# A change to a kernel

A Trainium2 kernel in raw Bass. Each change is traced through the code before it is run; then its result is given, and at the end why.

## The inputs

From the reference program:

~~~python
kernel_name = 'mk_adj_preln_d1_adj_r2_a637f5'
_drawn_inputs = setup_inputs
def setup_inputs(seed: int=0):
    np.random.seed(seed)
    _w = jnp.asarray
    def _rec_inputs():
        import jax
        import jax.numpy as jnp
        _gk = jax.random.key(seed)
        x = -0.0005207 + 1.001 * jax.random.normal(jax.random.fold_in(_gk, 1), (4096, 256), jnp.float32)
        _a = jax.random.bernoulli(jax.random.fold_in(_gk, 2), 0.00390625, (4096, 4096))
        _af = _a.astype(jnp.float32)
        adj = _af
        return (x, adj)
    x, adj = _rec_inputs()
    def _L0_gnn_setup():
        import jax, jax.numpy as jnp
        import numpy as np
        N = 2048
        INPUT_DIM = 256
        KEY_DIM = 64
        OUT_DIM = 256
        N_HEADS = 8
        IDENTITY_BIAS = 0.01
        MASK_VAL = 1e+16
        def _xavier(key, shape, gain=np.sqrt(2.0)):
            std = gain * np.sqrt(2.0 / (shape[-2] + shape[-1]))
            return jax.random.normal(key, shape, dtype=jnp.float32) * np.float32(std)
        key = jax.random.key(seed)
        kx, ka, kk, kq, kv, ko = jax.random.split(key, 6)
        node_matrix = jax.random.normal(kx, (N, INPUT_DIM), dtype=jnp.float32)
        adjacency_matrix = jax.random.bernoulli(ka, 0.01, (N, N)).astype(jnp.float32)
        Wks = _xavier(kk, (N_HEADS, INPUT_DIM, KEY_DIM))
        Wqs = _xavier(kq, (N_HEADS, INPUT_DIM, KEY_DIM))
        Wvs = _xavier(kv, (N_HEADS, INPUT_DIM, KEY_DIM))
        Wo = _xavier(ko, (N_HEADS, KEY_DIM, OUT_DIM))
        return {'node_matrix': node_matrix, 'adjacency_matrix': adjacency_matrix, 'Wks': Wks, 'Wqs': Wqs, 'Wvs': Wvs, 'Wo': Wo}
    _L0_gnn_all = _L0_gnn_setup()
    _L0_gnn_in = {k: v for k, v in _L0_gnn_all.items() if k in ('Wks', 'Wqs', 'Wvs', 'Wo')}
    del _L0_gnn_all
    return {'x': x, 'adj': adj, 'L0_gnn_Wks': _L0_gnn_in['Wks'], 'L0_gnn_Wqs': _L0_gnn_in['Wqs'], 'L0_gnn_Wvs': _L0_gnn_in['Wvs'], 'L0_gnn_Wo': _L0_gnn_in['Wo']}
def setup_inputs(seed=0):
    import zlib
    import numpy as np
    out = dict(_drawn_inputs(seed))
    spreads = {}
    factors = {}
    for name, (base, spread) in spreads.items():
        noise = np.random.default_rng([zlib.crc32(name.encode()), seed]).standard_normal(out[name].shape)
        drawn = base * np.exp(spread * noise) if base else spread * noise
        out[name] = jnp.asarray(drawn.astype(out[name].dtype))
    for name, factor in factors.items():
        out[name] = (out[name] * factor).astype(out[name].dtype)
    return out
~~~

## The kernel

This version passes the check below.

~~~python
from contextlib import ExitStack
import concourse.bass as bass
from concourse import mybir
from concourse.alu_op_type import AluOpType as ALU
ACT = mybir.ActivationFunctionType
AX_X = mybir.AxisListType.X
F32 = mybir.dt.float32
F32R = mybir.dt.float32r
BF16 = mybir.dt.bfloat16
N, D, HEADS, KD = 4096, 256, 8, 64
P = 128
DC = D // P
GROUP = 4
GROUPS = HEADS // GROUP
QT = 2
QW = QT * P
PAIRS = N // QW
STEPS = PAIRS * GROUP
MT = N // P
SLOT = 1024
SPT = N // SLOT
SLOTS = QT * SPT
LATE = 16
LC = N - LATE * P
TS = (MT - LATE) // 2
QUAD = P // 32
HALVES = 2
SP_MOVES = [[((j - d) % QUAD, j) for j in range(2 * half, 2 * half + 2) for d in (1, 3)] for half in range(HALVES)]
POOL_MOVES = [[((j - d) % QUAD, j) for j in range(2 * half, 2 * half + 2) for d in (0, 2)] for half in range(HALVES)]
MOVED = 16 * len(SP_MOVES[0])
OWN_EVERY = SLOT // QW
RING = 4
BANK = 512
CH = 512
CR = CH // P
NC = N // CH
XB = 4
EARLY = NC // 2
ADJ_BEHIND = (NC - 3, NC - 1)
EPS = 1e-5
SCALE = float(KD) ** -0.5
IDENTITY_BIAS = 0.01
MASK_VAL = 1e16
LOWEST = -3.0e38
PIECES = [(LC, N), (0, SLOT), (SLOT, LC)]
NE = len(PIECES)
START = 1
PT_START = 2
def count(i, h, per, extra):
    return i * (GROUP * per) + (h * per + extra)
def staged_in(j):
    return divmod(j - SPT, HALVES)
def ring_used(s):
    if s >= RING:
        return s - RING + 1 + RING
    return [b for b in range(TS) if b % RING == s][-1] + 1 - TS + RING
def wait_apart(engine, sem, value, passed):
    engine.wait_ge(sem, value)
    engine.sem_inc(passed, 1)
def group_programs(nc, sem, g, before, x, hT, adj, bias, Wk, Wq, Wv, Wo, base, result, t):
    (K2, V, S, B, PT, QH, QL, hq, wq, wq_first, wo, O, Oodd, RB, acc, res, ident, notI, diag, mx, negm, sums, den, rden,
     stats, mv, rstd, half, xb, hc, wk, wv, psS, psT, psO, psP, rden_scratch, ones_set, consts) = t
    norm = g == 0
    if not norm:
        late_used_before, late_moved_before, late_sent_before, slot_masked_before, projected_before, o_summed_before, head_added_before, bias_kept_before, pt_free_before, project_before, next_w_before, next_h_before = before
    heads = slice(g * GROUP, (g + 1) * GROUP)
    x_v = x.rearrange("(n r p) d -> n p r d", p=P, r=CR)
    psK = [[psS[pair][:, b * BANK:(b + 1) * BANK] for b in range(2)] for pair in range(GROUP // 2)]
    psV = [psO, psP]
    x_in = [sem(f"x_in{g}{b}") for b in range(XB)] if norm else []
    h_out = [sem(f"h_out{g}{b}") for b in range(XB)] if norm else []
    h_in = [] if norm else next_h_before + [sem(f"h_in{g}{n}") for n in range(EARLY, NC)]
    next_w = sem(f"next_w{g}") if g + 1 < GROUPS else None
    next_h = [sem(f"next_h{g}{n}") for n in range(EARLY)] if g + 1 < GROUPS else []
    (w_in, wv_in, wqf_in, wq_in, wo_in, half_set, stat1, aggr, var_ready, rstd_ready, normed, x_transposed, h_ready, k_proj, v_proj, k_hi, k_lo,
     v_act, v_dve) = (sem(f"{s}{g}") for s in (
         "w_in", "wv_in", "wqf_in", "wq_in", "wo_in", "half_set", "stat1", "aggr", "var_ready", "rstd_ready", "normed", "x_transposed", "h_ready",
         "k_proj", "v_proj", "k_hi", "k_lo", "v_act", "v_dve"))
    hq_in, base_in, stored = sem(f"hq_in{g}"), sem(f"base_in{g}"), sem(f"stored{g}")
    dve_passed, pool_passed = sem(f"dve_passed{g}"), sem(f"pool_passed{g}")
    late_moved = [[sem(f"late_moved{g}{q}{half}") for half in range(HALVES)] for q in range(QT)]
    late_sent = [[sem(f"late_sent{g}{q}{half}") for half in range(HALVES)] for q in range(QT)]
    adj_in = [[sem(f"adj_in{g}{q}{k}") for k in range(SPT)] for q in range(QT)]
    bias_kept = [sem(f"bias_kept{g}{q}") for q in range(QT)]
    res_free = sem(f"res_free{g}")
    (bias_conv, bias_ready, q_proj, q_hi, q_lo, scores_ready, slot_masked, row_ready, probs_ready,
     transposed, pt_act, pt_free, o_ready, projected, summed, den_ready, head_added,
     late_transposed, late_used, odd_copied, o_summed, rden_stored, rden_in) = (
        sem(f"{s}{g}") for s in (
            "bias_conv", "bias_ready", "q_proj", "q_hi", "q_lo", "scores_ready", "slot_masked", "row_ready",
            "probs_ready", "transposed", "pt_act", "pt_free", "o_ready", "projected", "summed", "den_ready",
            "head_added", "late_transposed", "late_used", "odd_copied", "o_summed",
            "rden_stored", "rden_in"))
    def wait_taken(engine, i, h, s):
        engine.wait_ge(pt_act, count(i, h, TS, s + 1 + PT_START))
    def T1(h):
        return S[:, (h + 1) % 2, 1, N - QT * LATE * P:N].rearrange("p (q n) -> p q n", q=QT)
    def last_step(i, h):
        return (i, h - 1) if h else (i - 1, GROUP - 1)
    def late_blocks(h, q, qi, qj):
        part = LATE * 32
        return (T1(h)[qi * 32:(qi + 1) * 32, q, qj * part:(qj + 1) * part],
                S[qj * 32:(qj + 1) * 32, h % 2, q, LC + qi * part:LC + (qi + 1) * part])
    def steps(engine, body):
        for h in range(GROUP):
            body(0, h, True, True, h > 0)
        with engine.Fori(1, PAIRS - 1) as i:
            for h in range(GROUP):
                body(i, h, True, True, True)
        for h in range(GROUP):
            body(PAIRS - 1, h, h + 1 < GROUP, h + 2 < GROUP, True)
    def project(pe, i, h):
        pe.wait_ge(o_ready, count(i, h, 1, 1 + START))
        pe.wait_ge(head_added, count(i, h, 1, START - 1))
        for q in range(QT):
            last = nc.tensor.matmul(psP[:, q * D:(q + 1) * D], O[:, q * P:(q + 1) * P], wo[:, h // 2, :], start=True, stop=True)
        last.then_inc(projected, 2)
    def sync_program(sp):
        def load_hq(i):
            sp.dma_start(hq[:, :, :], hT[:, :, bass.ds(i * QW, QW)]).then_inc(hq_in, 16)
        def load_x(n):
            sp.dma_start(xb[n % XB], x_v[n:n + 1, :, :, :].rearrange("a p r d -> p (a r) d")).then_inc(x_in[n % XB], 16)
        def load_h(n):
            sp.dma_start(hc[n], hT[:, :, n * CH:(n + 1) * CH]).then_inc(h_in[n], 16)
        def store_h(n):
            sp.wait_ge(h_ready, n + 1)
            sp.dma_start(hT[:, :, n * CH:(n + 1) * CH], hc[n]).then_inc(h_out[n % XB], 16)
        def load_weights(w, dst, arrived):
            for c in range(DC):
                sp.dma_start(dst[:, c, :].rearrange("p (h k) -> p h k", k=KD),
                             w[heads, c * P:(c + 1) * P, :].rearrange("h p k -> p h k")).then_inc(arrived, 16)
        def load_output_weights():
            Wo_v = Wo[heads, :, :].rearrange("(a e) k d -> e k a d", e=2)
            for e in range(2):
                sp.dma_start(wo[e * KD:(e + 1) * KD, :, :], Wo_v[e]).then_inc(wo_in, 16)
        def load_bias(i, q, k):
            rows = bias[bass.ds(i * QW + q * P, P), k * SLOT:(k + 1) * SLOT]
            sp.dma_start(B[:, q, k * SLOT:(k + 1) * SLOT], rows).then_inc(adj_in[q][k], 16)
        def next_bias(i, q, k):
            sp.wait_ge(slot_masked, count(i, 0, SLOTS, q * SPT + k + 1 - SLOTS))
            load_bias(i, q, k)
        def keep_bias(i, q):
            sp.wait_ge(bias_ready, i * SLOTS + SLOTS)
            sp.dma_start(bias[bass.ds(i * QW + q * P, P), :], B[:, q, :]).then_inc(bias_kept[q], 16)
        def first_rows():
            load_x(0)
            load_weights(Wk, wk, w_in)
            for n in range(1, XB):
                load_x(n)
            load_weights(Wv, wv, wv_in)
            load_weights(Wq, wq_first, wqf_in)
            load_output_weights()
            for n in range(NC):
                if n + XB < NC:
                    sp.wait_ge(x_transposed, n + 1)
                    load_x(n + XB)
                store_h(n)
                if n == 2:
                    sp.wait_ge(h_out[0], 16)
                    load_hq(0)
            for b in range(XB):
                sp.wait_ge(h_out[b], 16 * (NC // XB))
        def rows_again():
            sp.wait_ge(late_used_before, STEPS)
            sp.wait_ge(pt_free_before, RING + STEPS * TS)
            load_weights(Wv, wv, wv_in)
            for n in range(EARLY, NC):
                load_h(n)
            for q in range(QT):
                for half in range(HALVES):
                    sp.wait_ge(late_moved_before[q][half], MOVED * STEPS)
                    sp.wait_ge(late_sent_before[q][half], MOVED * STEPS)
            load_weights(Wq, wq_first, wqf_in)
            load_hq(0)
            sp.wait_ge(projected_before, STEPS + START)
            load_output_weights()
            for q in range(QT):
                sp.wait_ge(bias_kept_before[q], 16 * PAIRS)
                for k in range(SPT):
                    sp.wait_ge(slot_masked_before, SLOTS * STEPS + q * SPT + k + 1 - SLOTS)
                    load_bias(0, q, k)
        if norm:
            first_rows()
        else:
            rows_again()
        sp.wait_ge(k_proj, NC * (GROUP // 2))
        load_weights(Wq, wq, wq_in)
        sp.sem_inc(rden_stored, 16 * START)
        def move_late(i, h, q):
            sp.wait_ge(late_transposed, count(i, h, QT, q + 1))
            for half in range(HALVES):
                for qi, qj in SP_MOVES[half]:
                    src, dst = late_blocks(h, q, qi, qj)
                    sp.dma_start(dst, src).then_inc(late_moved[q][half], 16)
        def step(i, h, nxt, nxt2, prev):
            more = not (isinstance(i, int) and i == PAIRS - 1)
            bias_step = more and not norm and h == GROUP - 2
            move_late(i, h, 0)
            if bias_step:
                for k in range(2):
                    next_bias(i + 1, 0, k)
            move_late(i, h, 1)
            if bias_step:
                for k in range(2, SPT):
                    next_bias(i + 1, 0, k)
                for k in range(2):
                    next_bias(i + 1, 1, k)
            sp.wait_ge(den_ready, count(i, h, 1, 1))
            sp.dma_start(rden_scratch[h % 2], rden[:, :]).then_inc(rden_stored, 16)
            sp.wait_ge(rden_stored, count(i, h, 16, 16 + 16 * START))
            sp.wait_ge(o_ready, count(i, h, 1, START))
            sp.dma_start(RB[:, :], rden_scratch[h % 2].rearrange("p q -> (p q)").partition_broadcast(KD)).then_inc(rden_in, 16)
            if bias_step:
                for k in range(2, SPT):
                    next_bias(i + 1, 1, k)
            if norm and h < QT:
                keep_bias(i, h)
            if h == 1 and more:
                sp.wait_ge(q_proj, count(i, 4, 1, 0))
                load_hq(i + 1)
        steps(sp, step)
    def gpsimd_program(pool):
        def load_adj(i, q, k, first=False):
            if not first:
                if k == 0:
                    wait_apart(pool, bias_kept[q], i * 16, pool_passed)
                pool.wait_ge(slot_masked, count(i, 0, SLOTS, q * SPT + k + 1 - SLOTS))
            rows = adj[bass.ds(i * QW + q * P, P), k * SLOT:(k + 1) * SLOT]
            pool.dma_start(B[:, q, k * SLOT:(k + 1) * SLOT], rows).then_inc(adj_in[q][k], 16)
        def convert(i, q, k, own_slot):
            wait_apart(pool, adj_in[q][k], i * 16 + 16, pool_passed)
            part = B[:, q, k * SLOT:(k + 1) * SLOT]
            done = nc.gpsimd.tensor_scalar(part, part, -1.0, MASK_VAL / SCALE, ALU.add, ALU.mult)
            if k == own_slot:
                done.then_inc(bias_conv, 1)
                pool.wait_ge(bias_conv, i * QT + q + 1)
                own = B[:, q, bass.ds(i * QW + q * P, P)]
                done = nc.gpsimd.tensor_tensor(own, own, notI[:, :], ALU.mult)
            done.then_inc(bias_ready, 1)
        def move_late(i, h, q):
            wait_apart(pool, late_transposed, count(i, h, QT, q + 1), pool_passed)
            for half in range(HALVES):
                for qi, qj in POOL_MOVES[half]:
                    src, dst = late_blocks(h, q, qi, qj)
                    pool.dma_start(dst, src).then_inc(late_sent[q][half], 16)
        def load_base(i):
            pool.dma_start(acc[:, :, :], base[bass.ds(i * QW, QW), :].rearrange("(a p) d -> p a d", p=P)).then_inc(base_in, 16)
        def store(i):
            pool.wait_ge(head_added, count(i, GROUP - 1, 1, 1 + START))
            pool.dma_start(result[bass.ds(i * QW, QW), :].rearrange("(a p) d -> p a d", p=P), res[:, :, :]).then_inc(stored, 16)
        def inverse_deviation(n):
            pool.wait_ge(var_ready, n + 1)
            nc.gpsimd.tensor_tensor(rstd[:, n % XB, :], mv[:, n % XB, :, 1], half[:, :], ALU.pow).then_inc(rstd_ready, 1)
        def load_next_group():
            pool.wait_ge(late_used, STEPS - 1)
            for c in range(DC):
                pool.dma_start(wk[:, c, :].rearrange("p (h k) -> p h k", k=KD),
                               Wk[(g + 1) * GROUP:(g + 2) * GROUP, c * P:(c + 1) * P, :].rearrange("h p k -> p h k")).then_inc(next_w, 16)
            for n in range(EARLY):
                pool.dma_start(hc[n], hT[:, :, n * CH:(n + 1) * CH]).then_inc(next_h[n], 16)
        def constants():
            nc.gpsimd.memset(ident[:, :], 0.0).then_inc(ones_set, 1)
            nc.gpsimd.memset(notI[:, :], 1.0).then_inc(ones_set, 1)
            nc.gpsimd.memset(diag[:, :], 0.0).then_inc(ones_set, 1)
            pool.wait_ge(ones_set, 3)
            for m, fill in ((ident, 1.0), (notI, 0.0), (diag, IDENTITY_BIAS)):
                nc.gpsimd.affine_select(out=m[:, :], in_=m[:, :], compare_op=ALU.not_equal, fill=fill, base=0,
                                        pattern=[[-1, P]], channel_multiplier=1).then_inc(consts, 1)
            pool.wait_ge(consts, 3)
        pool.sem_inc(res_free, START)
        if norm:
            constants()
            pool.wait_ge(half_set, 1)
            for n in range(NC):
                inverse_deviation(n)
                if n in ADJ_BEHIND:
                    for k in range(SPT):
                        load_adj(0, ADJ_BEHIND.index(n), k, True)
            for q in range(QT):
                for k in range(SPT):
                    convert(0, q, k, 0)
        load_base(0)
        def step(i, h, more, prev, own_slot):
            adj_step, adj_rest = more and norm and h == GROUP - 2, more and norm and h == GROUP - 1
            move_late(i, h, 0)
            if adj_step:
                for k in range(2):
                    load_adj(i + 1, 0, k)
            if adj_rest:
                for k in range(2):
                    convert(i + 1, 1, k, own_slot)
            move_late(i, h, 1)
            if adj_step:
                for k in range(2, SPT):
                    load_adj(i + 1, 0, k)
                for k in range(2):
                    load_adj(i + 1, 1, k)
            if prev and h == 1:
                store(i - 1)
                load_base(i)
            if prev and h == 2:
                pool.wait_ge(stored, i * 16)
                pool.sem_inc(res_free, 1)
            if adj_step:
                for k in range(2):
                    convert(i + 1, 0, k, own_slot)
                for k in range(2, SPT):
                    load_adj(i + 1, 1, k)
                for k in range(2, SPT):
                    convert(i + 1, 0, k, own_slot)
            if adj_rest:
                for k in range(2, SPT):
                    convert(i + 1, 1, k, own_slot)
        for h in range(GROUP):
            step(0, h, True, False, 0)
        for own_slot in range(SPT):
            with pool.Fori(max(1, OWN_EVERY * own_slot - 1), OWN_EVERY * (own_slot + 1) - 1) as i:
                for h in range(GROUP):
                    step(i, h, True, True, own_slot)
        for h in range(GROUP):
            step(PAIRS - 1, h, False, True, 0)
        if g + 1 < GROUPS:
            load_next_group()
        store(PAIRS - 1)
        pool.wait_ge(stored, 16 * PAIRS)
    def tensor_program(pe):
        def transpose_x(n):
            pe.wait_ge(normed, n + 1)
            if n:
                pe.wait_ge(h_ready, n)
            for c in range(DC):
                for r in range(CR):
                    last = nc.tensor.transpose(psT[c][:, r * P:(r + 1) * P], xb[n % XB][:, r, c * P:(c + 1) * P], ident[:, :])
            last.then_inc(x_transposed, 1)
        def keys(n):
            if norm:
                pe.wait_ge(h_ready, n + 1)
            else:
                pe.wait_ge(h_in[n], 16)
                if n == 0:
                    pe.wait_ge(slot_masked_before, SLOTS * STEPS)
            for pair in range(GROUP // 2):
                if n >= 2:
                    pe.wait_ge(k_lo, (n - 2) * GROUP + 2 * (pair + 1))
                for c in range(DC):
                    last = nc.tensor.matmul(psK[pair][n % 2], wk[:, c, pair * P:(pair + 1) * P], hc[n][:, c, :],
                                            start=(c == 0), stop=(c == DC - 1))
                last.then_inc(k_proj, 1)
        def value_rows(n, halves=((0, v_act), (1, v_dve))):
            if n == 0:
                pe.wait_ge(wv_in, 16 * DC)
                if not norm:
                    pe.wait_ge(o_summed_before, STEPS + START)
                    pe.wait_ge(head_added_before, STEPS + START)
            for u, read in halves:
                if n:
                    pe.wait_ge(read, n)
                if n == EARLY and u == 1:
                    pe.wait_ge(q_lo, 2)
                for a in range(2):
                    m = 2 * u + a
                    for c in range(DC):
                        last = nc.tensor.matmul(psV[u][:, a * 256:(a + 1) * 256], hc[n][:, c, m * P:(m + 1) * P],
                                                wv[:, c, :], start=(c == 0), stop=(c == DC - 1))
                last.then_inc(v_proj, 1)
        def query(i, h, wait_hq, free, weights=wq):
            if wait_hq:
                pe.wait_ge(hq_in, i * 16 + 16)
            pe.wait_ge(q_lo, count(i, h, 1, 0))
            if not free:
                pe.wait_ge(head_added, count(i, h, 1, START - 4))
            for c in range(DC):
                last = nc.tensor.matmul(psP[:, 0:QW], weights[:, c, h * KD:(h + 2) * KD], hq[:, c, :],
                                        start=(c == 0), stop=(c == DC - 1))
            last.then_inc(q_proj, 2)
        def scores(i, h, j, first=False):
            q, k = divmod(j, SPT)
            if j == 0:
                pe.wait_ge(q_hi, count(i, h, 1, 1))
                pe.wait_ge(q_lo, count(i, h, 1, 1))
            if not (first and j < 2):
                pe.wait_ge(slot_masked, count(i, h, SLOTS, j - 1))
            for part, hi in ((QH, True), (QL, False)):
                for b in range(SLOT // BANK):
                    col = k * SLOT + b * BANK
                    last = nc.tensor.matmul(psS[j % 2][:, b * BANK:(b + 1) * BANK], part[:, h, q * P:(q + 1) * P],
                                            K2[:, h, col:col + BANK], start=hi, stop=not hi)
            last.then_inc(scores_ready, 1)
        def transposes(i, h, s):
            for e, (first_key, _) in enumerate(PIECES):
                if first_key == 2 * s * P:
                    pe.wait_ge(probs_ready, count(i, h, QT * NE, NE + e + 1))
            wait_taken(pe, i, h, s - 2)
            for a in range(2):
                for q in range(QT):
                    col = (2 * s + a) * P
                    last = nc.tensor.transpose(psT[s % 2][:, a * QW + q * P:a * QW + (q + 1) * P],
                                               S[:, h % 2, q, col:col + P], ident[:, :])
            last.then_inc(transposed, 1)
        def values(i, h, s):
            wait_taken(pe, i, h, s)
            if s == 0:
                pe.wait_ge(o_summed, count(i, h, 1, START))
            for a in range(2):
                last = nc.tensor.matmul(psO[a * KD:(a + 1) * KD, 0:QW], V[:, 2 * s + a, h * KD:(h + 1) * KD],
                                        PT[:, s % RING, a * QW:(a + 1) * QW], start=(s == 0), stop=(s == TS - 1))
            last.then_inc(pt_free, 1)
        def values_late(i, h, tiles):
            if tiles[0] == 0:
                for q in range(QT):
                    for half in range(HALVES):
                        pe.wait_ge(late_moved[q][half], count(i, h, MOVED, MOVED))
                        pe.wait_ge(late_sent[q][half], count(i, h, MOVED, MOVED))
            PTL = S[:, h % 2, :, LC:N].rearrange("p q (i m a) -> p m q i a", i=QUAD, a=32)
            for m in tiles:
                half_ = m % 2
                last = nc.tensor.matmul(psO[half_ * KD:(half_ + 1) * KD, 0:QW], V[:, MT - LATE + m, h * KD:(h + 1) * KD],
                                        PTL[:, m, :, :, :], start=False, stop=False)
            if tiles[-1] == LATE - 1:
                last.then_inc(late_used, 1)
        def step(i, h, nxt, nxt2, prev):
            i1, h1 = (i, h + 1) if h + 1 < GROUP else (i + 1, 0)
            i2, h2 = (i, h + 2) if h + 2 < GROUP else (i + 1, h + 2 - GROUP)
            for s in range(4):
                transposes(i, h, s)
                if nxt:
                    scores(i1, h1, 2 + s)
                if s == 1 and isinstance(i, int) and i == h == 0:
                    pe.wait_ge(v_dve, NC)
                if s == 1 and nxt2 and h % 2 == 0:
                    query(i2, h2, h2 == 0, isinstance(i, int) and i == 0 and h == 0)
            if isinstance(i, int) and i == h == 0:
                pe.wait_ge(v_act, NC)
            for s in range(4):
                values(i, h, s)
            for s in range(4, 6):
                transposes(i, h, s)
                if nxt:
                    scores(i1, h1, 2 + s)
            transposes(i, h, 6)
            transposes(i, h, 7)
            if nxt2:
                scores(i2, h2, 0)
            if prev and h % 2 == 0:
                if nxt2:
                    pe.wait_ge(q_lo, count(i2, h2, 1, 2))
                project(pe, *last_step(i, h))
            if nxt2:
                scores(i2, h2, 1)
            values_late(i, h, range(LATE))
            for s in range(4, TS):
                values(i, h, s)
        pe.sem_inc(pt_free, RING)
        pe.sem_inc(projected, START)
        if norm:
            pe.wait_ge(consts, 3)
            transpose_x(0)
            transpose_x(1)
        if norm:
            pe.wait_ge(w_in, 16 * DC)
        else:
            pe.wait_ge(next_w_before, 16 * DC)
        for n in range(NC):
            keys(n)
            if n == 0 and not norm:
                project_before(pe)
            if norm and n + 2 < NC:
                transpose_x(n + 2)
            if 0 < n <= EARLY:
                value_rows(n - 1)
            if n == EARLY + 1:
                pe.wait_ge(wqf_in, 16 * DC)
                pe.wait_ge(v_dve, EARLY)
                query(0, 0, True, True, wq_first)
        value_rows(EARLY, ((0, v_act),))
        pe.wait_ge(k_lo, NC * GROUP - GROUP // 2)
        scores(0, 0, 0, True)
        pe.wait_ge(k_lo, NC * GROUP)
        scores(0, 0, 1, True)
        value_rows(EARLY, ((1, v_dve),))
        for n in range(1, 3):
            scores(0, 0, 2 * n, True)
            scores(0, 0, 2 * n + 1, True)
            value_rows(EARLY + n)
        scores(0, 0, 6, True)
        scores(0, 0, 7, True)
        scores(0, 1, 0)
        scores(0, 1, 1)
        value_rows(EARLY + 3)
        pe.wait_ge(wo_in, 16 * 2)
        pe.wait_ge(wq_in, 16 * DC)
        steps(pe, step)
        if g == GROUPS - 1:
            project(pe, PAIRS - 1, GROUP - 1)
    def scalar_program(act):
        def relu(n):
            act.wait_ge(x_transposed, n + 1)
            for c in range(DC):
                last = nc.scalar.activation(hc[n][:, c, :], psT[c][:, :], ACT.Relu)
            last.then_inc(h_ready, 1)
        def keys_hi(n):
            for h in range(GROUP):
                act.wait_ge(k_proj, n * (GROUP // 2) + h // 2 + 1)
                rows = slice(h % 2 * KD, (h % 2 + 1) * KD)
                nc.scalar.activation(K2[0:KD, h, n * CH:(n + 1) * CH], psK[h // 2][n % 2][rows, :], ACT.Copy).then_inc(k_hi, 1)
        def value_rows(n):
            act.wait_ge(v_proj, 2 * n + 1)
            nc.scalar.activation(V[:, n * CR:n * CR + 2, :], psV[0][:, :].rearrange("p (a n) -> p a n", a=2),
                                 ACT.Copy).then_inc(v_act, 1)
        def query_hi(i, h):
            act.wait_ge(q_proj, count(i, h, 1, 2))
            for e in range(2):
                for half_ in range(2):
                    last = nc.scalar.activation(QH[half_ * KD:(half_ + 1) * KD, h + e, :], psP[e * KD:(e + 1) * KD, 0:QW],
                                                ACT.Copy)
            last.then_inc(q_hi, 2)
        def exps(i, h, q, e):
            if e == 0:
                act.wait_ge(row_ready, count(i, h, QT, q + 1))
            part = S[:, h % 2, q, PIECES[e][0]:PIECES[e][1]]
            nc.scalar.activation(part, part, ACT.Exp, bias=negm[:, h % 2, q:q + 1],
                                 accum_out=sums[:, h % 2, q, e:e + 1]).then_inc(probs_ready, 1)
        def take_slot(i, h, s):
            act.wait_ge(transposed, count(i, h, TS, s + 1))
            act.wait_ge(pt_free, count(i, h, TS, ring_used(s)))
            nc.scalar.activation(PT[:, s % RING, :], psT[s % 2][:, :], ACT.Copy).then_inc(pt_act, 1)
        def step(i, h, nxt, nxt2, prev):
            i1, h1 = (i, h + 1) if h + 1 < GROUP else (i + 1, 0)
            i2, h2 = (i, h + 2) if h + 2 < GROUP else (i + 1, h + 2 - GROUP)
            take_slot(i, h, 0)
            exps(i, h, 1, NE - 1)
            take_slot(i, h, 1)
            take_slot(i, h, 2)
            if nxt2 and h % 2 == 0:
                query_hi(i2, h2)
            take_slot(i, h, 3)
            if nxt:
                exps(i1, h1, 0, 0)
            take_slot(i, h, 4)
            if nxt:
                exps(i1, h1, 0, 1)
            take_slot(i, h, 5)
            if nxt:
                exps(i1, h1, 0, 2)
            take_slot(i, h, 6)
            take_slot(i, h, 7)
            if nxt:
                exps(i1, h1, 1, 0)
                exps(i1, h1, 1, 1)
            act.wait_ge(pt_free, count(i, h, TS, TS + RING))
            act.wait_ge(o_ready, count(i, h, 1, START))
            nc.scalar.activation(Oodd[:, :], psO[KD:2 * KD, 0:QW], ACT.Copy).then_inc(odd_copied, 1)
        if norm:
            relu(0)
            relu(1)
        for n in range(NC):
            keys_hi(n)
            if norm and n + 2 < NC:
                relu(n + 2)
            if 0 < n <= EARLY:
                value_rows(n - 1)
            if n == EARLY + 1:
                query_hi(0, 0)
        act.sem_inc(pt_act, PT_START)
        value_rows(EARLY)
        value_rows(EARLY + 1)
        exps(0, 0, 0, 0)
        exps(0, 0, 0, 1)
        value_rows(EARLY + 2)
        exps(0, 0, 0, 2)
        exps(0, 0, 1, 0)
        exps(0, 0, 1, 1)
        value_rows(EARLY + 3)
        steps(act, step)
    def vector_program(dve):
        def statistics(n):
            b = n % XB
            dve.wait_ge(x_in[b], 16 * (n // XB + 1))
            for r in range(CR):
                nc.vector.bn_stats(stats[:, b, r, :], xb[b][:, r, :]).then_inc(stat1, 1)
            dve.wait_ge(stat1, (n + 1) * CR)
            for r in range(CR):
                nc.vector.bn_aggr(mv[:, b, r, :], stats[:, b, r, :]).then_inc(aggr, 1)
            dve.wait_ge(aggr, (n + 1) * CR)
            nc.vector.tensor_scalar(mv[:, b, :, 1], mv[:, b, :, 1], EPS, None, ALU.add).then_inc(var_ready, 1)
        def normalise(n):
            b = n % XB
            dve.wait_ge(rstd_ready, n + 1)
            for r in range(CR):
                last = nc.vector.tensor_scalar(xb[b][:, r, :], xb[b][:, r, :], mv[:, b, r, 0:1],
                                               rstd[:, b, r:r + 1], ALU.subtract, ALU.mult)
            last.then_inc(normed, 1)
        def keys_lo(n):
            for h in range(GROUP):
                dve.wait_ge(k_hi, n * GROUP + h + 1)
                rows = slice(h % 2 * KD, (h % 2 + 1) * KD)
                cols = slice(n * CH, (n + 1) * CH)
                nc.vector.tensor_tensor(K2[KD:2 * KD, h, cols], psK[h // 2][n % 2][rows, :], K2.bitcast(F32)[0:KD, h, cols],
                                        ALU.subtract).then_inc(k_lo, 1)
        def value_rows(n):
            dve.wait_ge(v_proj, 2 * n + 2)
            nc.vector.tensor_copy(V[:, n * CR + 2:n * CR + 4, :],
                                  psV[1][:, :].rearrange("p (a n) -> p a n", a=2)).then_inc(v_dve, 1)
        def query_lo(i, h, e):
            dve.wait_ge(q_hi, count(i, h, 1, 2))
            for half_ in range(2):
                rows = slice(half_ * KD, (half_ + 1) * KD)
                last = nc.vector.tensor_tensor(QL[rows, h + e, :], psP[e * KD:(e + 1) * KD, 0:QW],
                                               QH.bitcast(F32)[rows, h + e, :], ALU.subtract)
            last.then_inc(q_lo, 1)
        def mask(i, h, j, first=False):
            q, k = divmod(j, SPT)
            if h == 0 and norm:
                dve.wait_ge(bias_ready, i * SLOTS + (j + 1))
            if h == 0 and not norm:
                dve.wait_ge(adj_in[q][k], i * 16 + 16)
            if not first and j >= SPT:
                tq, half = staged_in(j)
                dve.wait_ge(late_moved[tq][half], count(i, h, MOVED, 0))
                dve.wait_ge(late_sent[tq][half], count(i, h, MOVED, 0))
            wait_apart(dve, scores_ready, count(i, h, SLOTS, j + 1), dve_passed)
            part = S[:, h % 2, q, k * SLOT:(k + 1) * SLOT]
            nc.vector.tensor_tensor_reduce(out=part, in0=psS[j % 2][:, :], in1=B[:, q, k * SLOT:(k + 1) * SLOT],
                                           scale=SCALE, scalar=LOWEST, op0=ALU.add, op1=ALU.max,
                                           accum_out=mx[:, h % 2, q, k:k + 1]).then_inc(slot_masked, 1)
            if k == SPT - 1:
                dve.wait_ge(slot_masked, count(i, h, SLOTS, j + 1))
                own = S[:, h % 2, q, bass.ds(i * QW + q * P, P)]
                nc.vector.tensor_tensor(own, own, diag[:, :], ALU.add)
                nc.vector.tensor_reduce(negm[:, h % 2, q:q + 1], mx[:, h % 2, q, :], AX_X, ALU.max,
                                        negate=True).then_inc(row_ready, 1)
        def transpose_late(i, h, q, before):
            dve.wait_ge(probs_ready, count(i, h, QT * NE, q * NE + 1))
            if before:
                if q == 0:
                    dve.wait_ge(transposed, count(i, h, TS, 0))
                else:
                    dve.wait_ge(late_used, count(i, h, 1, 0))
            src = S[:, h % 2, q, LC:N].rearrange("p (n b) -> p n b", b=32)
            dst = T1(h)[:, q, :].rearrange("p (j m a) -> p m j a", j=QUAD, a=32)
            nc.vector.transpose(dst, src).then_inc(late_transposed, 1)
        def denominators(i, h):
            dve.wait_ge(probs_ready, count(i, h, QT * NE, QT * NE))
            nc.vector.tensor_reduce(den[:, :], sums[:, h % 2, :, :], AX_X, ALU.add).then_inc(summed, 1)
            dve.wait_ge(summed, count(i, h, 1, 1))
            dve.wait_ge(rden_stored, count(i, h, 16, 16 * START))
            nc.vector.reciprocal(rden[:, :], den[:, :]).then_inc(den_ready, 1)
        def sum_halves(i, h):
            dve.wait_ge(odd_copied, count(i, h, 1, 1))
            nc.vector.tensor_tensor(Oodd[:, :], psO[0:KD, 0:QW], Oodd[:, :], ALU.add).then_inc(o_summed, 1)
            dve.wait_ge(o_summed, count(i, h, 1, 1 + START))
            dve.wait_ge(rden_in, count(i, h, 16, 16))
            dve.wait_ge(projected, count(i, h, 1, START - h % 2))
            half_ = h % 2
            nc.vector.tensor_tensor(O[half_ * KD:(half_ + 1) * KD, :].rearrange("k (q p) -> k q p", q=QT),
                                    Oodd[:, :].rearrange("k (q p) -> k q p", q=QT),
                                    RB[:, :].rearrange("k (p q) -> k q p", q=QT), ALU.mult).then_inc(o_ready, 1)
        def add_heads(i, h):
            dve.wait_ge(projected, count(i, h, 1, 1 + START))
            if h == GROUP - 1:
                dve.wait_ge(res_free, i + START)
            if h == 1:
                dve.wait_ge(base_in, i * 16 + 16)
            else:
                dve.wait_ge(head_added, count(i, h, 1, START - 1))
            dst = res if h == GROUP - 1 else acc
            nc.vector.tensor_tensor(dst[:, :, :], psP[:, :].rearrange("p (q d) -> p q d", q=QT), acc[:, :, :],
                                    ALU.add).then_inc(head_added, 2)
        def step(i, h, nxt, nxt2, prev):
            i1, h1 = (i, h + 1) if h + 1 < GROUP else (i + 1, 0)
            i2, h2 = (i, h + 2) if h + 2 < GROUP else (i + 1, h + 2 - GROUP)
            if nxt:
                mask(i1, h1, 2)
                mask(i1, h1, 3)
            if prev:
                sum_halves(*last_step(i, h))
            if nxt:
                mask(i1, h1, 4)
                mask(i1, h1, 5)
            if nxt2 and h % 2 == 0:
                query_lo(i2, h2, 0)
                query_lo(i2, h2, 1)
            denominators(i, h)
            if h % 2 and not (isinstance(i, int) and i == 0 and h == 1):
                add_heads(*((i, 1) if h == 3 else (i - 1, 3)))
            if nxt:
                mask(i1, h1, 6)
                mask(i1, h1, 7)
            if nxt:
                transpose_late(i1, h1, 0, True)
            if nxt2:
                mask(i2, h2, 0)
                mask(i2, h2, 1)
            if nxt:
                transpose_late(i1, h1, 1, True)
        if norm:
            nc.vector.memset(half[:, :], -0.5).then_inc(half_set, 1)
            statistics(0)
            for n in range(1, XB):
                statistics(n)
                normalise(n - 1)
            normalise(XB - 1)
        for n in range(NC):
            keys_lo(n)
            if norm and XB < n + XB <= NC:
                normalise(n + XB - 1)
            if norm and n + XB < NC:
                statistics(n + XB)
            if 0 < n <= EARLY:
                value_rows(n - 1)
            if n == EARLY + 1:
                for e in range(2):
                    query_lo(0, 0, e)
        dve.sem_inc(head_added, START)
        dve.sem_inc(o_summed, START)
        dve.sem_inc(o_ready, START)
        if norm:
            dve.wait_ge(consts, 3)
            for b in range(XB):
                dve.wait_ge(h_out[b], 16 * (NC // XB))
        for n in range(SLOTS // 2 - 1):
            mask(0, 0, 2 * n, first=True)
            mask(0, 0, 2 * n + 1, first=True)
            if n == 2:
                transpose_late(0, 0, 0, False)
            value_rows(EARLY + n)
        mask(0, 0, 6, first=True)
        mask(0, 0, 7, first=True)
        mask(0, 1, 0)
        mask(0, 1, 1)
        value_rows(EARLY + 3)
        transpose_late(0, 0, 1, False)
        steps(dve, step)
        sum_halves(PAIRS - 1, GROUP - 1)
        add_heads(PAIRS - 1, GROUP - 1)
    return ((sync_program, gpsimd_program, tensor_program, scalar_program, vector_program),
            (late_used, late_moved, late_sent, slot_masked, projected, o_summed, head_added, bias_kept, pt_free,
             lambda pe: project(pe, PAIRS - 1, GROUP - 1), next_w, next_h))
def build(nc, x, adj, Wk, Wq, Wv, Wo, out):
    hT = nc.dram_tensor("hT_scratch", [P, DC, N], F32, kind="Internal").ap()
    bias = nc.dram_tensor("bias_scratch", [N, N], BF16, kind="Internal").ap()
    rden_scratch = nc.dram_tensor("rden_scratch", [2, P, QT], F32, kind="Internal").ap()
    partial = nc.dram_tensor("partial_scratch", [N, D], F32, kind="Internal").ap()
    with ExitStack() as ctx:
        def sb(name, shape, dt=F32):
            return ctx.enter_context(nc.sbuf_tensor(name, shape, dt))
        def sem(name):
            return ctx.enter_context(nc.semaphore(name))
        K2 = sb("K2", [P, GROUP, N], F32R)
        V = sb("V", [P, MT, GROUP * KD])
        S = sb("S", [P, 2, QT, N])
        B = sb("B", [P, QT, N], BF16)
        PT = sb("PT", [P, RING, 2 * QW])
        QH = sb("QH", [P, GROUP, QW], F32R)
        QL = sb("QL", [P, GROUP, QW], F32R)
        hq = sb("hq", [P, DC, QW])
        wq = sb("wq", [P, DC, GROUP * KD])
        wo = sb("wo", [P, GROUP // 2, D])
        O = sb("O", [P, QW])
        Oodd = sb("Oodd", [KD, QW])
        RB = sb("RB", [KD, QW])
        acc = sb("acc", [P, QT, D])
        res = sb("res", [P, QT, D])
        ident = sb("ident", [P, P])
        notI = sb("notI", [P, P], BF16)
        diag = sb("diag", [P, P])
        mx = sb("mx", [P, 2, QT, SPT])
        negm = sb("negm", [P, 2, QT])
        sums = sb("sums", [P, 2, QT, NE])
        den = sb("den", [P, QT])
        rden = sb("rden", [P, QT])
        stats = sb("stats", [P, XB, CR, 6])
        mv = sb("mv", [P, XB, CR, 2])
        rstd = sb("rstd", [P, XB, CR])
        half = sb("half", [P, CR])
        psS = [ctx.enter_context(nc.psum_tensor(f"psS{j}", [P, SLOT], F32)) for j in range(2)]
        psT = [ctx.enter_context(nc.psum_tensor(f"psT{j}", [P, BANK], F32)) for j in range(2)]
        psO = ctx.enter_context(nc.psum_tensor("psO", [P, BANK], F32))
        psP = ctx.enter_context(nc.psum_tensor("psP", [P, BANK], F32))
        xb = [S[:, 1, 1, b * 1024:(b + 1) * 1024].rearrange("p (r d) -> p r d", d=D) for b in range(XB)]
        hc = [S[:, n // 4, 0, n % 4 * 1024:(n % 4 + 1) * 1024].rearrange("p (c n) -> p c n", c=DC) for n in range(NC)]
        wk = wq
        wq_first = S[:, 0, 1, 0:512].rearrange("p (c n) -> p c n", c=DC)
        wv = PT[:, 0, :].rearrange("p (c n) -> p c n", c=DC)
        ones_set, consts = sem("ones_set"), sem("consts")
        tiles = (K2, V, S, B, PT, QH, QL, hq, wq, wq_first, wo, O, Oodd, RB, acc, res, ident, notI, diag, mx, negm, sums, den, rden,
                 stats, mv, rstd, half, xb, hc, wk, wv, psS, psT, psO, psP, rden_scratch, ones_set, consts)
        programs, before = [], None
        for g in range(GROUPS):
            program, before = group_programs(nc, sem, g, before, x, hT, adj, bias, Wk, Wq, Wv, Wo, x if g == 0 else partial,
                                             out if g == GROUPS - 1 else partial, tiles)
            programs.append(program)
        with nc.Block() as block:
            @block.sync
            def _(sp):
                for sync_program, _, _, _, _ in programs:
                    sync_program(sp)
            @block.gpsimd
            def _(pool):
                for _, gpsimd_program, _, _, _ in programs:
                    gpsimd_program(pool)
            @block.tensor
            def _(pe):
                for _, _, tensor_program, _, _ in programs:
                    tensor_program(pe)
            @block.scalar
            def _(act):
                for _, _, _, scalar_program, _ in programs:
                    scalar_program(act)
            @block.vector
            def _(dve):
                for _, _, _, _, vector_program in programs:
                    vector_program(dve)
def kernel(x, adj, L0_gnn_Wks, L0_gnn_Wqs, L0_gnn_Wvs, L0_gnn_Wo):
    import concourse.bacc as bacc
    import numpy as np
    from concourse.bass_utils import run_bass_kernel_spmd
    nc = bacc.Bacc("TRN2", target_bir_lowering=False, num_devices=1)
    arrays, args = {}, []
    for name, a in (("x", x), ("adj", adj), ("Wk", L0_gnn_Wks), ("Wq", L0_gnn_Wqs), ("Wv", L0_gnn_Wvs), ("Wo", L0_gnn_Wo)):
        a = np.ascontiguousarray(a)
        arrays[f"in_{name}"] = a
        args.append(nc.dram_tensor(f"in_{name}", a.shape, mybir.dt.from_np(a.dtype), kind="ExternalInput").ap())
    out = nc.dram_tensor("out", [N, D], F32, kind="ExternalOutput").ap()
    build(nc, *args, out)
    r = run_bass_kernel_spmd(nc, [arrays], core_ids=[0])
    return r.results[0]["out"]
~~~

## The check

Each version is built for the chip and then run in the instruction-level simulator with its race detector on. The run must end, and the outputs must be finite and agree with the reference within bounds. A version can fail by a data race, a semaphore race, a deadlock, NaN or inf, wrong values, a read of memory that it has not written, or a refusal by the build. The simulator fills memory that was never written with NaN and refuses most reads of bytes that still belong to an earlier tile.

## Change 1, to the kernel above

~~~diff
--- before.py
+++ after.py
@@ -62,7 +62,7 @@
      stats, mv, rstd, half, xb, hc, wk, wv, psS, psT, psO, psP, rden_scratch, ones_set, consts) = t
     norm = g == 0
     if not norm:
-        late_used_before, late_moved_before, late_sent_before, slot_masked_before, projected_before, o_summed_before, head_added_before, bias_kept_before, pt_free_before, project_before, next_w_before, next_h_before = before
+        late_used_before, late_moved_before, late_sent_before, slot_masked_before, projected_before, o_copied_before, head_added_before, bias_kept_before, pt_free_before, project_before, next_w_before, next_h_before = before
     heads = slice(g * GROUP, (g + 1) * GROUP)
     x_v = x.rearrange("(n r p) d -> n p r d", p=P, r=CR)
     psK = [[psS[pair][:, b * BANK:(b + 1) * BANK] for b in range(2)] for pair in range(GROUP // 2)]
@@ -85,11 +85,11 @@
     res_free = sem(f"res_free{g}")
     (bias_conv, bias_ready, q_proj, q_hi, q_lo, scores_ready, slot_masked, row_ready, probs_ready,
      transposed, pt_act, pt_free, o_ready, projected, summed, den_ready, head_added,
-     late_transposed, late_used, odd_copied, o_summed, rden_stored, rden_in) = (
+     late_transposed, late_used, o_copied, o_summed, rden_stored, rden_in) = (
         sem(f"{s}{g}") for s in (
             "bias_conv", "bias_ready", "q_proj", "q_hi", "q_lo", "scores_ready", "slot_masked", "row_ready",
             "probs_ready", "transposed", "pt_act", "pt_free", "o_ready", "projected", "summed", "den_ready",
-            "head_added", "late_transposed", "late_used", "odd_copied", "o_summed",
+            "head_added", "late_transposed", "late_used", "o_copied", "o_summed",
             "rden_stored", "rden_in"))
     def wait_taken(engine, i, h, s):
         engine.wait_ge(pt_act, count(i, h, TS, s + 1 + PT_START))
@@ -209,7 +209,8 @@
             sp.dma_start(rden_scratch[h % 2], rden[:, :]).then_inc(rden_stored, 16)
             sp.wait_ge(rden_stored, count(i, h, 16, 16 + 16 * START))
             sp.wait_ge(o_ready, count(i, h, 1, START))
-            sp.dma_start(RB[:, :], rden_scratch[h % 2].rearrange("p q -> (p q)").partition_broadcast(KD)).then_inc(rden_in, 16)
+            rows = slice(h % 2 * KD, (h % 2 + 1) * KD)
+            sp.dma_start(RB[rows, :], rden_scratch[h % 2].rearrange("p q -> (p q)").partition_broadcast(KD)).then_inc(rden_in, 16)
             if bias_step:
                 for k in range(2, SPT):
                     next_bias(i + 1, 1, k)
@@ -251,6 +252,15 @@
         def inverse_deviation(n):
             pool.wait_ge(var_ready, n + 1)
             nc.gpsimd.tensor_tensor(rstd[:, n % XB, :], mv[:, n % XB, :, 1], half[:, :], ALU.pow).then_inc(rstd_ready, 1)
+        def sum_halves(i, h):
+            rows = slice(h % 2 * KD, (h % 2 + 1) * KD)
+            wait_apart(pool, o_copied, count(i, h, 1, 1 + START), pool_passed)
+            nc.gpsimd.tensor_tensor(O[rows, :], O[rows, :], Oodd[rows, :], ALU.add).then_inc(o_summed, 1)
+            wait_apart(pool, o_summed, count(i, h, 1, 1), pool_passed)
+            wait_apart(pool, rden_in, count(i, h, 16, 16), pool_passed)
+            own = O[rows, :].rearrange("k (q p) -> k q p", q=QT)
+            nc.gpsimd.tensor_tensor(own, own, RB[rows, :].rearrange("k (p q) -> k q p", q=QT), ALU.mult).then_inc(o_ready, 1)
+            wait_apart(pool, o_ready, count(i, h, 1, 1 + START), pool_passed)
         def load_next_group():
             pool.wait_ge(late_used, STEPS - 1)
             for c in range(DC):
@@ -268,6 +278,7 @@
                                         pattern=[[-1, P]], channel_multiplier=1).then_inc(consts, 1)
             pool.wait_ge(consts, 3)
         pool.sem_inc(res_free, START)
+        pool.sem_inc(o_ready, START)
         if norm:
             constants()
             pool.wait_ge(half_set, 1)
@@ -295,6 +306,8 @@
                     load_adj(i + 1, 0, k)
                 for k in range(2):
                     load_adj(i + 1, 1, k)
+            if prev or h:
+                sum_halves(*last_step(i, h))
             if prev and h == 1:
                 store(i - 1)
                 load_base(i)
@@ -319,6 +332,7 @@
                     step(i, h, True, True, own_slot)
         for h in range(GROUP):
             step(PAIRS - 1, h, False, True, 0)
+        sum_halves(PAIRS - 1, GROUP - 1)
         if g + 1 < GROUPS:
             load_next_group()
         store(PAIRS - 1)
@@ -350,7 +364,7 @@
             if n == 0:
                 pe.wait_ge(wv_in, 16 * DC)
                 if not norm:
-                    pe.wait_ge(o_summed_before, STEPS + START)
+                    pe.wait_ge(o_copied_before, STEPS + START)
                     pe.wait_ge(head_added_before, STEPS + START)
             for u, read in halves:
                 if n:
@@ -400,7 +414,7 @@
         def values(i, h, s):
             wait_taken(pe, i, h, s)
             if s == 0:
-                pe.wait_ge(o_summed, count(i, h, 1, START))
+                pe.wait_ge(o_copied, count(i, h, 1, START))
             for a in range(2):
                 last = nc.tensor.matmul(psO[a * KD:(a + 1) * KD, 0:QW], V[:, 2 * s + a, h * KD:(h + 1) * KD],
                                         PT[:, s % RING, a * QW:(a + 1) * QW], start=(s == 0), stop=(s == TS - 1))
@@ -549,7 +563,10 @@
                 exps(i1, h1, 1, 1)
             act.wait_ge(pt_free, count(i, h, TS, TS + RING))
             act.wait_ge(o_ready, count(i, h, 1, START))
-            nc.scalar.activation(Oodd[:, :], psO[KD:2 * KD, 0:QW], ACT.Copy).then_inc(odd_copied, 1)
+            act.wait_ge(projected, count(i, h, 1, START - h % 2))
+            rows = slice(h % 2 * KD, (h % 2 + 1) * KD)
+            nc.scalar.activation(Oodd[rows, :], psO[KD:2 * KD, 0:QW], ACT.Copy)
+            nc.scalar.activation(O[rows, :], psO[0:KD, 0:QW], ACT.Copy).then_inc(o_copied, 1)
         if norm:
             relu(0)
             relu(1)
@@ -562,6 +579,7 @@
             if n == EARLY + 1:
                 query_hi(0, 0)
         act.sem_inc(pt_act, PT_START)
+        act.sem_inc(o_copied, START)
         value_rows(EARLY)
         value_rows(EARLY + 1)
         exps(0, 0, 0, 0)
@@ -645,16 +663,6 @@
             dve.wait_ge(summed, count(i, h, 1, 1))
             dve.wait_ge(rden_stored, count(i, h, 16, 16 * START))
             nc.vector.reciprocal(rden[:, :], den[:, :]).then_inc(den_ready, 1)
-        def sum_halves(i, h):
-            dve.wait_ge(odd_copied, count(i, h, 1, 1))
-            nc.vector.tensor_tensor(Oodd[:, :], psO[0:KD, 0:QW], Oodd[:, :], ALU.add).then_inc(o_summed, 1)
-            dve.wait_ge(o_summed, count(i, h, 1, 1 + START))
-            dve.wait_ge(rden_in, count(i, h, 16, 16))
-            dve.wait_ge(projected, count(i, h, 1, START - h % 2))
-            half_ = h % 2
-            nc.vector.tensor_tensor(O[half_ * KD:(half_ + 1) * KD, :].rearrange("k (q p) -> k q p", q=QT),
-                                    Oodd[:, :].rearrange("k (q p) -> k q p", q=QT),
-                                    RB[:, :].rearrange("k (p q) -> k q p", q=QT), ALU.mult).then_inc(o_ready, 1)
         def add_heads(i, h):
             dve.wait_ge(projected, count(i, h, 1, 1 + START))
             if h == GROUP - 1:
@@ -672,8 +680,6 @@
             if nxt:
                 mask(i1, h1, 2)
                 mask(i1, h1, 3)
-            if prev:
-                sum_halves(*last_step(i, h))
             if nxt:
                 mask(i1, h1, 4)
                 mask(i1, h1, 5)
@@ -712,8 +718,6 @@
                 for e in range(2):
                     query_lo(0, 0, e)
         dve.sem_inc(head_added, START)
-        dve.sem_inc(o_summed, START)
-        dve.sem_inc(o_ready, START)
         if norm:
             dve.wait_ge(consts, 3)
             for b in range(XB):
@@ -731,10 +735,9 @@
         value_rows(EARLY + 3)
         transpose_late(0, 0, 1, False)
         steps(dve, step)
-        sum_halves(PAIRS - 1, GROUP - 1)
         add_heads(PAIRS - 1, GROUP - 1)
     return ((sync_program, gpsimd_program, tensor_program, scalar_program, vector_program),
-            (late_used, late_moved, late_sent, slot_masked, projected, o_summed, head_added, bias_kept, pt_free,
+            (late_used, late_moved, late_sent, slot_masked, projected, o_copied, head_added, bias_kept, pt_free,
              lambda pe: project(pe, PAIRS - 1, GROUP - 1), next_w, next_h))
 def build(nc, x, adj, Wk, Wq, Wv, Wo, out):
     hT = nc.dram_tensor("hT_scratch", [P, DC, N], F32, kind="Internal").ap()
@@ -757,8 +760,8 @@
         wq = sb("wq", [P, DC, GROUP * KD])
         wo = sb("wo", [P, GROUP // 2, D])
         O = sb("O", [P, QW])
-        Oodd = sb("Oodd", [KD, QW])
-        RB = sb("RB", [KD, QW])
+        Oodd = sb("Oodd", [P, QW])
+        RB = sb("RB", [P, QW])
         acc = sb("acc", [P, QT, D])
         res = sb("res", [P, QT, D])
         ident = sb("ident", [P, P])
~~~

### Trace

1. Hunks in order.
- `before` tuple: `o_summed_before` becomes `o_copied_before`.
- Semaphore `odd_copied` is renamed `o_copied`.
- SP: the broadcast goes to `RB[rows, :]`, rows by `h % 2`.
- Pool: new `sum_halves` (add `O += Oodd`, then `O *= RB`, on `rows`); waits `o_copied`, `o_summed`, `rden_in`, `o_ready`.
- Pool: takes over `sem_inc(o_ready, START)`.
- Pool step: `sum_halves(*last_step(i, h))` if `prev or h`, and once after the loops.
- PE `value_rows` and `values`: wait on `o_copied` instead of `o_summed`.
- ACT step: new `projected` wait; two copies out of `psO`, into `Oodd[rows]` and `O[rows]`; seed `sem_inc(o_copied, START)`.
- DVE: `sum_halves`, its calls and the seeds of `o_summed` and `o_ready` are removed.
- `Oodd`, `RB` grow to `[P, QW]`.

2. Space and operands. Bytes per partition stay 1024 for each of `Oodd` and `RB`, so SBUF use is unchanged. Pool's operands are all SBUF fp32, with all three on the same `rows` (0-63 or 64-127). Each Q7 core rereads only partitions it wrote itself, and the `o_summed` wait stands between the two instructions as well. The ACT copy into `O[64:128]` from `psO[0:64]` starts at a quadrant boundary, the same form as `query_hi`. `own` is in place with identical patterns for input and output.

3. Counts, with step number t = 4i+h, t = 0..63.
- `o_copied` = 1 + finished ACT steps. Pool waits t+2: the copies of step t.
- `o_summed` has no seed now. Pool waits t+1: its own add.
- `rden_in` waits 16(t+1).
- `o_ready` = 1 + finished sums. `project` waits t+2; SP and ACT wait t+1, which is sum t-1.
- Pool calls: the first loop has `prev=False`, so h=1,2,3 give sums 0,1,2. i=1,h=0 gives (0,3). The last loop gives up to 62 and the tail gives 63. That is 64 calls, in order.

4. `psO`. Can PE overwrite it before ACT has read both halves? `values` at s=0 waits `o_copied >= t+1`, the increment on ACT's second copy of step t-1. The Trainium skill ("PSUM — Partial Sum Buffer") gives the ScalarE queue as strict FIFO with engine-attached increments firing at completion, and `query_hi` relies on a last-instruction increment over several copies in the same way. ACT reads after `pt_free >= 8t+12`, the last `values` matmul. Group 1 uses `psO` as `psV[0]` after `o_copied_before >= 65`. DVE no longer touches the bank in the steps. The `o_copied` wait closes this.

5. `O`, `Oodd`, `RB` reuse.
- ACT's writes at step t follow `o_ready >= t+1`, so Pool's reads of the same rows at t-2 are complete.
- `projected` starts at 1 and rises by 2 per `project`. Even t waits t+1: the project of t-1, which reads all of `O`. Odd t waits t: already the earlier pair. t=0 needs 1, t=2 needs 3, t=63 needs 63.
- PE step t (even) issues `project(t-1)` before `values(4..7)`, so it precedes ACT's tail without a cycle.
- `project(t)` for odd t waits `o_ready >= t+2`, covering both halves.
- SP's `RB` write follows `o_ready >= t+1`.
All three buffers are written before their first read.

6. Deadlock? Pool step t: `move_late(t,0)`, `move_late(t,1)`, then `sum(t-1)`.
- `late_transposed` for (t,1) comes at the end of DVE step t-1. It needs `late_used` of t-1 and the scores of (t+1,1), which follow `project(t-2)` in PE step t-1 when t-1 is even. That needs sum t-2, done in Pool step t-1.
- With `adj_step` (h=2, t even) the loads before the sum wait `slot_masked` up to mask (i,3,5), in DVE step t. Those need scores (i,3,2..5) from PE step t, issued before `project(t-1)`. They also need `late_moved`/`late_sent` of step t. SP's `move_late(t)` follows SP step t-1, which waits only on sum t-2.
- `bias_kept` for i+1 needs `keep_bias(i,1)` after SP step h=1, which waits sum of h=0, done in Pool step h=1.
- `store(i-1)` at h=1 needs `add_heads(i-1,3)`, which needs `project(t-2)`, whose sum ran in Pool step h=0.
- The h=3 converts (q=1, k=0,1) precede sum(i,2), and their loads went out in h=2. mask(i+1,0,0) in DVE step h=2 needs the convert after sum(i,1); that sum needs only ACT step h=1 and `rden_in`.
- Tail: sum 63 needs ACT step 63 and SP step 63, neither needing later Pool work. `load_next_group` follows, then PE's `keys(0)`, `project_before` (`o_ready >= 65`), DVE's `add_heads`, `store`.
No cycle is found.

7. Group boundary. ACT's first write of `O` in group 1 waits only on seeds, but it follows `pt_free` from PE matmuls that come after `project_before` in PE order. SP's first `RB` write of group 1 follows `projected_before >= 65`, which follows sum 63. The seed of `o_ready` is Pool's second instruction, and Pool's increments come later in its own stream.

8. Waits removed from DVE. `denominators(t)` writes `den`, last read by `reciprocal(t-1)` on DVE. Before, DVE's `rden_in` wait in `sum_halves(t-1)` lay behind SP's `den_ready` wait and so ordered the two. Now the `rden_stored` wait comes only after the reduce. The wait before it is `probs_ready >= 6t+6`, from `exps(t,1,2)` in ACT step t. That follows ACT's tail of t-1, which waits `o_ready` for sum t-2; that wait alone gives reciprocal t-2 only. The masks of step t wait `late_moved` of step t; SP issues those after its step t-1, which waited `den_ready >= t`. So mask(t+1,4) closes it for t up to 62.

9. Last step, t=63, `nxt` false: no masks run. DVE step 62 waited `late_moved` of 62 only. `denominators(63)` waits `probs_ready` for `exps(63,1,2)`, after ACT tail 62: `pt_free` of step 62 and `projected >= 63`. Does any of this lie behind reciprocal 62? PE `values_late(62)` needs `late_moved(62)`, issued before SP's `den_ready` wait for 62. PE `transposes(63,0)` follows PE step 62, which had scores (63,2..7) waiting `slot_masked` for mask (63,j-2), at most (63,5), all before `denominators(62)` in DVE order. So no cross-engine chain carries it. On DVE itself, `transpose_late(63,0)` waits `transposed`, and mask(63,7) waits `slot_masked` on its own completion, an instruction issued after reciprocal 62. That self-wait, with in-order completion on the FIFO queue, places the write of `den` after the read.

10. `rden` is written after `rden_stored >= 16t+16`, unchanged. `sums` of step t is rewritten by `exps(t+2,0,0)` after `row_ready` from a mask that follows `denominators(t)` and its `summed` self-wait.

11. Semaphore values. `o_copied` rises to t+2 only after PE passed its wait at t+1, because the copies follow `pt_free`. `o_ready` has one incrementing engine, followed by its own wait. `rden_in` has one DMA in flight: SP's next one waits `o_ready >= t+2`, behind Pool's wait.

12. Weighing. The arithmetic is the same sum and scale, and no certain fault is found. The riskiest new access is ACT's write of `O[rows]` against `project`'s read, closed by `act.wait_ge(projected, count(i, h, 1, START - h % 2))`. Residual risk lies in `Oodd`, covered only through the second copy's increment. A pass is expected.

Verdict before the run: it passes the check (chance of passing: 72 in 100).

### Result

The version passed the check. It also gave the right result on a Trainium2 chip.

## Why change 1 passed

A near version failed with a data race:

~~~text
RaceCondition: Serialization hazard (Pool instruction with Q7 core 0 reading SBUF partitions 64-79 then Pool instruction with Q7 core 4 reading SBUF partitions 64-79): the earlier instruction is Pool instruction #96 and engine Pool is only synchronized with Pool instructions through #95 when the current instruction issues; two Q7 cores both reading, or both writing, the same 16 SBUF partitions at the same time can corrupt data and hang the Pool engine (seen on trn2 hardware). Make the Pool engine wait for the earlier instruction's completion before it issues the current one.
Earlier instruction:
[cut]
~~~

From that version to this one:

~~~diff
--- before.py
+++ after.py
@@ -261,4 +261,5 @@
             own = O[rows, :].rearrange("k (q p) -> k q p", q=QT)
             nc.gpsimd.tensor_tensor(own, own, RB[rows, :].rearrange("k (p q) -> k q p", q=QT), ALU.mult).then_inc(o_ready, 1)
+            wait_apart(pool, o_ready, count(i, h, 1, 1 + START), pool_passed)
         def load_next_group():
             pool.wait_ge(late_used, STEPS - 1)
~~~

The move of `sum_halves` puts two new instructions on Pool, working on `rows`, among Pool's existing 128-partition instructions. The deciding rule comes from the near version's message: two Q7 cores reading, or writing, the same 16 SBUF partitions at once is a hazard, so Pool must wait for the earlier instruction's completion.

The message has core 0, then core 4, reading partitions 64-79. The instructions are cut. Likely the earlier is the odd-head multiply on `O[rows, :]`, rows 64-127, its first 16 partitions taken by core 0; likely the later is the `tensor_scalar` in `convert`, where core 4 serves 64-79. At i=0, h=2, `sum_halves(0, 1)` is followed by `convert(i + 1, 0, k, own_slot)`, whose `tensor_scalar` waits only on `adj_in`.

`wait_apart(pool, o_ready, count(i, h, 1, 1 + START), pool_passed)` holds Pool until `o_ready` reaches t+2, the multiply's own increment. The `o_summed` wait does the same after the add. In the kernel before the change the compute instructions in Pool's steps all spanned partitions 0-127.

The Trainium skill ("GPSIMD Engine Reference") says consecutive Pool instructions are no barrier between cores. The version without the wait on a chip: not run.

The trace in hindsight. No step found this risk. Steps 4-6 closed the `psO`, `O` and deadlock questions with correct counts, but the trailing `o_ready` wait appears only in steps 1 and 11, never as ordering the multiply against the next `convert`; step 12 ranked ACT's write of `O[rows]` riskiest.

Step 7, "Pool's second instruction", is false for group 1, the case under discussion: the seed follows all of group 0's Pool program.

Step 9, "So no cross-engine chain carries it", is false: `exps(63,1,0)`, ahead of `exps(63,1,2)` on ACT, waits for the `row_ready` that DVE raises after mask(63,7), an instruction behind reciprocal 62 in DVE order. The closing self-wait is correct.

Steps 2 and 4 leaned on `query_hi` as precedent. The pass settles step 12's doubt on `Oodd` for the race detector.

To carry over. When work moves onto Pool with operands that start at partition 64, check the Pool instructions before and after it: where another Q7 core may touch the same 16 partitions, a wait on the earlier instruction's completion semaphore must stand between them, even if they share no data.
